# A change to a kernel

A Trainium2 kernel in Tile. Each change is traced through the code before it is run; then its result is given, and at the end why.

## The inputs

The reference program's inputs, by name, type and shape:

~~~text
x: float32 [4, 512, 288]
cond_1152: float32 [4, 288]
L0_cond_P: float32 [288, 64]
L0_cond_W: float32 [2016, 288]
L0_cond_b: float32 [2016]
L1_cond_W_qkv: float32 [288, 864]
L1_cond_b_qkv: float32 [864]
L1_cond_W_proj: float32 [288, 288]
L1_cond_b_proj: float32 [288]
L1_cond_W_fc1: float32 [288, 1152]
L1_cond_b_fc1: float32 [1152]
L1_cond_W_fc2: float32 [1152, 288]
L1_cond_b_fc2: float32 [288]
L1_cond_W_ada: float32 [288, 1728]
L1_cond_b_ada: float32 [1728]
L2_cond_w_qkv: float32 [288, 864]
L2_cond_b_qkv: float32 [864]
L2_cond_w_proj: float32 [288, 288]
L2_cond_b_proj: float32 [288]
L2_cond_qn_g: float32 [18]
L2_cond_qn_b: float32 [18]
L2_cond_kn_g: float32 [18]
L2_cond_kn_b: float32 [18]
L2_cond_w1: float32 [288, 1152]
L2_cond_b1: float32 [1152]
L2_cond_w2: float32 [1152, 288]
L2_cond_b2: float32 [288]
L2_cond_w_ada: float32 [288, 1728]
L2_cond_b_ada: float32 [1728]
L3_cond_w_adaln: float32 [288, 1728]
L3_cond_b_adaln: float32 [1728]
L3_cond_w_qkv: float32 [288, 864]
L3_cond_b_qkv: float32 [864]
L3_cond_w_proj: float32 [288, 288]
L3_cond_b_proj: float32 [288]
L3_cond_w_gate: float32 [288, 4]
L3_cond_w1: float32 [4, 288, 1152]
L3_cond_b1: float32 [4, 1152]
L3_cond_w2: float32 [4, 1152, 288]
L3_cond_b2: float32 [4, 288]
~~~

## The kernel

This version passes the check below. Parts that the changes do not touch are left out, as marked.

~~~python
import itertools
from contextlib import ExitStack
import concourse.bass as bass
import concourse.tile as tile
from concourse import mybir
from concourse._compat import with_exitstack
from concourse.masks import make_identity
F32 = mybir.dt.float32
AF = mybir.ActivationFunctionType
ALU = mybir.AluOpType
AX = mybir.AxisListType
PSUM = bass.MemoryType.PSUM
# ... lines 13 to 20 stand in the diff
D = 64
NSK = D * (D - 1) // 2
SQUARINGS = 16
ORDER = 10
SCALE = HD ** -0.5
DIAG = 1e-30
@with_exitstack
def cond_seq_kernel(ctx: ExitStack, tc: tile.TileContext, a: dict, out: bass.AP):
# ... lines 29 to 40 left out
    matmul, transpose = InOrder(nc.tensor).matmul, InOrder(nc.tensor).transpose
    dma = nc.sync.dma_start
    ctx.enter_context(nc.allow_non_contiguous_dma(reason="small vectors and padded heads"))
    const = ctx.enter_context(tc.tile_pool(name="const", bufs=1))
    wattn = ctx.enter_context(tc.tile_pool(name="wattn", bufs=2))
# ... lines 46 to 56 stand in the diff
    dma(P_in, a["L0_cond_P"].rearrange("(k p) d -> p k d", p=KP))
    cond = const.tile([B, C], F32, name="cond")
    nc.scalar.dma_start(cond, a["cond_1152"])
    x = []
    for b in range(B):
        xb = const.tile([128, NT, C], F32, name=f"x{b}")
        nc.scalar.dma_start(xb, a["x"][b].rearrange("(p j) c -> p j c", j=NT))
        x.append(xb)
    ident = const.tile([128, 128], F32, name="ident")
    make_identity(nc, ident)
    ones = const.tile([1, 128], F32, name="ones")
    nc.gpsimd.memset(ones, 1.0)
    eps6 = const.tile([128, 1], F32, name="eps6")
# ... lines 70 to 83 stand in the diff
        nc.gpsimd.affine_select(
            out=sumsel[:, g, 4 * g:4 * g + 4], in_=sumsel[:, g, 4 * g:4 * g + 4],
            compare_op=ALU.not_equal, fill=1.0, base=-HD,
            pattern=[[-HS, 4]], channel_multiplier=1,
# ... lines 88 to 149 stand in the diff
    nc.gpsimd.memset(scT[KP:KP + 1, KC - 1, :], 1.0)
    pt = pmm("p_sc")
    for k in range(KC):
        transpose(pt[:KP, k * B:(k + 1) * B], sc[:, k * KP:(k + 1) * KP], ident[:B, :B])
# ... lines 154 to 169 stand in the diff
        X = l0.tile([D, 2 * D], F32, name="X")
        At = l0.tile([D, C], F32, name="At")
        Wt = l0.tile([D, D], F32, name="Wt")
        pt = pmm("p_G")
        for k in range(KC):
            matmul(pt[:D, :D], P_in[:, k, :], P_in[:, k, :], start=(k == 0), stop=(k == KC - 1))
        nc.vector.scalar_tensor_tensor(X[:, :D], ident[:D, :D], DIAG, pt[:D, :D], ALU.mult, ALU.add)
        nc.vector.tensor_copy(X[:, D:], ident[:D, :D])
        pt = pmm("p_At")
        for k in range(KC):
            transpose(pt[:D, k * KP:(k + 1) * KP], P_in[:, k, :], ident[:KP, :KP])
        nc.vector.tensor_copy(Wt, pt[:D, :D])
        nc.scalar.copy(At, pt[:D, :C])
        minus = l0.tile([D, D], F32, name="minus")
        nc.gpsimd.memset(minus, -1.0)
        nc.gpsimd.affine_select(out=minus, in_=minus, compare_op=ALU.is_gt, fill=0.0, base=0,
                                pattern=[[-1, D]], channel_multiplier=1)
# ... lines 187 to 220 left out
        def skew_and_exp():
# ... lines 222 to 237 left out
            pv = pmm("p_v")
# ... lines 239 to 257 left out
            for h in range(2):
                r = slice(h * D, (h + 1) * D)
                nc.gpsimd.affine_select(out=up[r], in_=up[r], compare_op=ALU.is_gt, fill=0.0, base=0,
                                        pattern=[[0, 2], [1, D]], channel_multiplier=-1)
            for _ in range(2 * 20 - 1):
                yield
            pt = pmm("p_up")
# ... lines 265 to 269 left out
            S = l0.tile([128, 4, D], F32, name="S")
# ... lines 271 to 283 left out
            E = S
            for n in range(ORDER, 1, -1):
                p = products(f"p_ser{n}", S, E)
                yield
                E = l0w.tile([128, 4, D], F32, tag="E", name=f"ser{n}")
# ... lines 289 to 291 left out
            for n in range(SQUARINGS):
                p = products(f"p_sq{n}", E, E)
                yield
                E2 = l0w.tile([128, 4, D], F32, tag="E", name=f"sq{n}")
                dve(nc.vector.scalar_tensor_tensor(E2.rearrange("i m j -> i (m j)"), E.rearrange("i m j -> i (m j)"),
                                                   2.0, p, ALU.mult, ALU.add))
                E = E2
                yield
            Eb = l0.tile([D, B, D], F32, name="Eb")
            for b in range(B):
                nc.scalar.copy(Eb[:, b, :], E[(b % 2) * D:(b % 2 + 1) * D, 2 + b // 2, :])
            Rm.append(Eb)
        def modulations():
            md = l0.tile([128, C], F32, name="md")
            nc.gpsimd.memset(md, 0.0)
            was = {}
            def load(n):
                w, bias = (("L1_cond_W_ada", "L1_cond_b_ada"), ("L2_cond_w_ada", "L2_cond_b_ada"),
                           ("L3_cond_w_adaln", "L3_cond_b_adaln"))[n // 2]
                wa = was[n] = l0w.tile([KP + 1, KC, 3 * C], F32, tag="wa", name=f"wa{n}", bufs=2)
                cols = slice(n % 2 * 3 * C, (n % 2 + 1) * 3 * C)
                nc.scalar.dma_start(wa[0:KP], a[w][:, cols].rearrange("(k p) n -> p k n", p=KP))
                nc.scalar.dma_start(wa[KP:KP + 1, KC - 1, :], row(a[bias][cols]))
            for n in range(2):
                load(n)
            yield
# ... lines 318 to 324 stand in the diff
                    for s in range(3):
                        matmul(p[s * 32:s * 32 + B, :C], scT[0:kk(k), k, :],
                                         was[n][0:kk(k), k, s * C:(s + 1) * C], start=(k == 0), stop=(k == KC - 1))
                for s in range(2):
                    q = (2 * half + s) * 32
                    nc.scalar.copy(md[q:q + B], p[s * 32:s * 32 + B, :C])
                nc.scalar.copy(gr[:, half, :], p[64:64 + B, :C])
                dma(grow[(n * B):(n + 1) * B, :], gr[:, half, :])
                yield
                if n + 2 < 6:
                    load(n + 2)
# ... lines 336 to 344 stand in the diff
                yield
        def featT():
# ... lines 347 to 353 stand in the diff
        gram_step(0)
        for i in range(D):
            if i + 1 < D:
                gram_step(i + 1)
            next(main, None)
            sign_step(i)
            next(main, None)
            next(side, None)
            if i == 40:
                WA.append(load_attn(0, "L1_cond_W_qkv", "L1_cond_b_qkv", "L1_cond_W_proj", "L1_cond_b_proj"))
                WM.append(load_mlp(0, "L1_cond_W_fc1", "L1_cond_b_fc1", "L1_cond_W_fc2", "L1_cond_b_fc2"))
        for _ in main:
            pass
        for _ in side:
            pass
        E = Rm[0]
        dg = l0.tile([D, 4], F32, name="dg")
        norm, rnorm, sign4 = (dg[:, n:n + 1] for n in range(3))
        junk = l0.tile([D, D], F32, name="junk")
        nc.vector.scalar_tensor_tensor(junk, Nm, 2.0, ident[:D, :D], ALU.mult, ALU.mult, accum_out=norm)
        nc.vector.reciprocal(rnorm, norm)
        pt = pmm("p_E")
        transpose(pt[:D, :D], X[:, D:], ident[:D, :D])
        Em = l0.tile([D, D], F32, name="Em")
        nc.scalar.copy(Em, pt[:D, :D])
        pt = pmm("p_Q")
        matmul(pt[:D, :C], Em, At, start=True, stop=True)
        nc.vector.tensor_scalar_mul(QT, pt[:D, :C], rnorm)
        pt = pmm("p_U")
# ... lines 383 to 407 left out
    NB, LOOK = 3 * B, 10
    work = ctx.enter_context(tc.tile_pool(name="work", bufs=2))
    def normalize(l, part, b, after=None):
        while after is not None and after not in done:
            yield
        xn = []
        mv = work.tile([128, NT, 2], F32, tag="mv", name=f"mv{l}_{part}_{b}")
        for j in range(NT):
            s6 = work.tile([128, 6], F32, tag="s6", name=f"s6_{l}_{part}_{b}_{j}", bufs=4)
            vector.bn_stats(s6, x[b][:, j, :])
            vector.bn_aggr(mv[:, j, :], s6)
            yield
        r = work.tile([128, 2, NT], F32, tag="rstd", name=f"rstd{l}_{part}_{b}")
        y, t, var = r[:, 0, :], r[:, 1, :], mv[:, :, 1]
        scalar.activation(y, var, AF.Ln, bias=eps6)
        scalar.activation(y, y, AF.Exp, scale=-0.5)
        yield
        vector.scalar_tensor_tensor(t, var, 1e-6, y, ALU.add, ALU.mult)
        vector.tensor_mul(t, t, y)
        vector.tensor_scalar(t, t, -0.5, 1.5, ALU.mult, ALU.add)
# ... lines 428 to 434 stand in the diff
        XN[l, part, b] = xn
    XN, done = {}, set()
# ... lines 437 to 443 stand in the diff
        r = (2 * l + part) * B + b
        matmul(p[:, :C], ident[:6 * B, r:r + 1].to_broadcast([6 * B, 128]), grow, start=True, stop=True)
        t = work.tile([128, C], F32, tag="gate", name=f"gate{l}_{part}_{b}")
        scalar.copy(t, p[:, :C])
        return t
    def add_gated(l, part, b, j, src, g):
# ... lines 450 to 465 stand in the diff
    def mlp_out(l, b, j, gs, w2, b2):
        p = pmm(f"p_y{l}_{b}_{j}")
        for f in range(NF):
            matmul(p[:, :C], gs[f][:, j * 128:(j + 1) * 128], w2[:, f, :], start=(f == 0),
                             stop=(b2 is None and f == NF - 1))
        if b2 is not None:
            matmul(p[:, :C], ones, b2, start=False, stop=True)
        return p[:, :C]
    def preload():
        tc.keep_in_program_order(nc.scalar.preload_act_table_set("natural_log_exp_and_others"))
    def expert(e, pool=None):
# ... lines 477 to 588 stand in the diff
            dma(r, R.pop(n).rearrange("h (q c) -> (h q) c", c=64))
            yield
# ... lines 591 to 604 stand in the diff
            for _ in inverse:
                pass
            gt = gate(l, 0, b)
            yield 0.5
            for j in range(NT):
                p = pmm(f"p_o{n}_{j}")
                for g in range(NG):
                    matmul(p[:, :C], o[g][:, j * 128:(j + 1) * 128], WA[l][2][:, g, :],
                                     start=(g == 0), stop=(g == NG - 1))
                    if g == 1:
                        yield 0.98
                add_gated(l, 0, b, j, p[:, :C], gt)
                if j == NT - 1:
                    done.add(n)
# ... lines 619 to 627 stand in the diff
        def attend(n, fill, total, norms):
            left = 0.0
            for step in range(8 * NG):
                g, s = divmod(step, 8)
# ... lines 632 to 638 stand in the diff
                if s == 8 - 2 and G + 1 < NG * NB:
                    take_maxima(G + 1)
                if s % 2 == 0:
                    give_values()
# ... lines 643 to 652 stand in the diff
                pass
            for _ in norms:
                pass
        def give_values():
            if not ready:
                return
            G, c = ready.pop()
            if c == 0:
                PO[0] = pacc(f"p_av{G}")
            sum_values(G, PO[0], c, E[:2])
            del E[:2]
            if c == NT - 1:
                t = at.tile([128, T], F32, tag="o", name=f"o{G}", bufs=7)
                scalar.copy(t, PO[0])
                n, g = divmod(G, NG)
                O[n].append(t)
                if g == 0:
                    R[n] = scratch.tile([H, T], F32, tag="sd", name=f"sd{n}")
                dma(R[n][4 * g:4 * g + 4, :], t.rearrange("(h r) c -> h r c", r=HS)[:, HD])
        def weave(gens, order):
            for c in order:
                if c != ".":
                    next(gens["LI".index(c) if len(gens) > 1 else 0], None)
                yield
        def until_none(gen):
            for cost in gen:
# ... lines 679 to 723 stand in the diff
                WM.append(load_mlp(1, "L2_cond_w1", "L2_cond_b1", "L2_cond_w2", "L2_cond_b2"))
            if n == 2 * B:
                WM.append(expert(0))
        give_values()
        for _ in finish(NB - 1, invert(NB - 1)):
            pass
# ... lines 730 to 740 stand in the diff
        p = pacc("p_logit")
# ... lines 742 to 750 stand in the diff
        nc.vector.tensor_reduce(mx, lg, AX.X, ALU.max)
        ex = pool.tile([128, n16, NE], F32, name="ex")
        nc.vector.tensor_sub(ex, lg, mx.to_broadcast([128, n16, NE]))
        nc.scalar.activation(ex, ex, AF.Exp)
        rank = pool.tile([128, n16, NE], F32, name="rank")
        for e in range(NE):
            nc.gpsimd.memset(rank[:, :, e:e + 1], float(NE - 1 - e))
        cmp = pool.tile([128, n16, 1], F32, name="cmp")
        for i in range(NE):
            for e in range(i + 1, NE):
                nc.vector.tensor_tensor(cmp, lg[:, :, i:i + 1], lg[:, :, e:e + 1], ALU.is_ge)
                nc.vector.tensor_sub(rank[:, :, i:i + 1], rank[:, :, i:i + 1], cmp)
                nc.vector.tensor_add(rank[:, :, e:e + 1], rank[:, :, e:e + 1], cmp)
        cw = pool.tile([128, n16, NE], F32, name="cw")
        nc.vector.scalar_tensor_tensor(cw.rearrange("p n e -> p (n e)"), rank.rearrange("p n e -> p (n e)"),
                                       1.5, ex.rearrange("p n e -> p (n e)"), ALU.is_lt, ALU.mult)
        tot = pool.tile([128, n16, 1], F32, name="tot")
        nc.vector.tensor_reduce(tot, cw, AX.X, ALU.add)
        nc.vector.reciprocal(tot, tot)
        nc.vector.tensor_mul(cw, cw, tot.to_broadcast([128, n16, NE]))
        acc = []
        for b in range(B):
            p = pmm(f"p_cw{b}")
            for j in range(NT):
                transpose(p[:NE, j * 128:(j + 1) * 128], cw[:, b * NT + j, :], ident)
            cwT = pool2.tile([NE, T], F32, tag="cwT", name=f"cwT{b}")
            nc.scalar.copy(cwT, p[:NE, :])
            t = pool.tile([128, NT, C], F32, name=f"acc{b}")
            for j in range(NT):
                p = pmm(f"p_b2{b}_{j}")
                matmul(p[:, :C], cwT[:, j * 128:(j + 1) * 128], b2e, start=True, stop=True)
                nc.scalar.copy(t[:, j, :], p[:, :C])
# ... lines 783 to 794 stand in the diff
                                                   cw[:, n, e:e + 1], acc[b][:, j, :], ALU.mult, ALU.add)
                    if gt is not None:
                        add_gated(l, 1, b, j, acc[b][:, j, :], gt)
                if gt is not None:
                    dma(out[b].rearrange("(p j) c -> p j c", j=NT), x[b])
_INS = ['x', 'cond_1152', 'L0_cond_P', 'L0_cond_W', 'L0_cond_b',
        'L1_cond_W_qkv', 'L1_cond_b_qkv', 'L1_cond_W_proj', 'L1_cond_b_proj', 'L1_cond_W_fc1', 'L1_cond_b_fc1',
        'L1_cond_W_fc2', 'L1_cond_b_fc2', 'L1_cond_W_ada', 'L1_cond_b_ada',
        'L2_cond_w_qkv', 'L2_cond_b_qkv', 'L2_cond_w_proj', 'L2_cond_b_proj', 'L2_cond_qn_g', 'L2_cond_qn_b',
        'L2_cond_kn_g', 'L2_cond_kn_b', 'L2_cond_w1', 'L2_cond_b1', 'L2_cond_w2', 'L2_cond_b2', 'L2_cond_w_ada',
        'L2_cond_b_ada',
        'L3_cond_w_adaln', 'L3_cond_b_adaln', 'L3_cond_w_qkv', 'L3_cond_b_qkv', 'L3_cond_w_proj',
        'L3_cond_b_proj', 'L3_cond_w_gate', 'L3_cond_w1', 'L3_cond_b1', 'L3_cond_w2', 'L3_cond_b2']
_OUTS = [((4, 512, 288), 'float32')]
def kernel(**inputs):
# ... lines 810 to 812 left out
    from concourse import mybir as _mybir
    from concourse.bass_utils import run_bass_kernel_spmd as _run
# ... lines 815 to 821 left out
    for i, (shape, dtype) in enumerate(_OUTS):
        dt = _mybir.dt.from_np(_np.dtype(dtype))
        outs.append(nc.dram_tensor(f"out_{i}_dram", shape, dt, kind="ExternalOutput").ap())
# ... lines 825 to 828 left out
~~~

## The check

Each version is built for the chip and then run in the instruction-level simulator with its race detector on. The run must end, and the outputs must be finite and agree with the reference within bounds. A version can fail by a data race, a semaphore race, a deadlock, NaN or inf, wrong values, a read of memory that it has not written, or a refusal by the build. The simulator fills memory that was never written with NaN and refuses most reads of bytes that still belong to an earlier tile. Tile gives a tile its slot at its first write; tiles of one tag take their slots in the order in which the code first writes them, while other ready work may be reordered; a deadlock over slots is found when the kernel is built.

## Change 1, to the kernel above

~~~diff
--- before.py
+++ after.py
@@ -13,8 +13,14 @@
 B, T, C = 4, 512, 288
 NT = 4
 KC, KP = 3, 96
+KW, TAIL, STRIPS = 2, 32, 3
 H, HD, HS = 16, 18, 32
+VS = HD + 1
 NG = 4
+HP = 7
+QP = HP * HD
+QK = 2 * C
+NQ = -(-QK // QP)
 FF = 1152
 NF = FF // 128
 NE = 4
@@ -46,11 +52,11 @@
     wmlp = ctx.enter_context(tc.tile_pool(name="wmlp", bufs=1))
     ps = ctx.enter_context(tc.tile_pool(name="ps", bufs=2, space=PSUM))
     def pmm(name):
-        return ps.tile([128, 512], F32, tag="mm", name=name)
+        return ps.tile([128, 512], F32, tag="mm", name=name, bufs=3)
     def pbig(name):
         return ps.tile([128, 2, 512], F32, tag="big", name=name)
     def pacc(name):
-        return ps.tile([128, 512], F32, tag="acc", name=name)
+        return ps.tile([128, 512], F32, tag="acc", name=name, bufs=1)
     def row(v):
         return v.rearrange("(o n) -> o n", o=1)
     P_in = const.tile([KP, KC, D], F32, name="P_in")
@@ -70,14 +76,6 @@
     nc.gpsimd.memset(eps6, 1e-6)
     eps5 = const.tile([128, 1], F32, name="eps5")
     nc.gpsimd.memset(eps5, 1e-5)
-    bcast = const.tile([H, NG, 128], F32, name="bcast")
-    nc.gpsimd.memset(bcast, 0.0)
-    nc.gpsimd.affine_select(
-        out=bcast.rearrange("m g (h r) -> m g h r", r=HS),
-        in_=bcast.rearrange("m g (h r) -> m g h r", r=HS),
-        compare_op=ALU.not_equal, fill=1.0, base=0,
-        pattern=[[-4, NG], [-1, 4], [0, HS]], channel_multiplier=1,
-    )
     sumsel = const.tile([128, NG, H], F32, name="sumsel")
     nc.gpsimd.memset(sumsel, 0.0)
     for g in range(NG):
@@ -88,62 +86,87 @@
         )
     ones18 = const.tile([128, 1], F32, name="ones18")
     nc.vector.tensor_reduce(ones18, sumsel[:, 0, 0:4], AX.X, ALU.add)
-    def head_mask(t, width, val):
-        nc.gpsimd.memset(t, val)
-        for base, mult in ((0, 1), (HD - 1, -1)):
-            nc.gpsimd.affine_select(
-                out=t, in_=t, compare_op=ALU.is_ge, fill=0.0, base=base,
-                pattern=[[-mult * HS, 4], [0, width]], channel_multiplier=mult,
-            )
-    varsel = const.tile([128, 4, HS], F32, name="varsel")
-    head_mask(varsel, HS, 1.0 / HD)
-    def feat_tile(pool, name):
-        t = pool.tile([KP + 1, KC, T], F32, name=name)
-        nc.gpsimd.memset(t[KP:KP + 1, KC - 1, :], 1.0)
-        return t
-    hT = [feat_tile(const, f"hT{i}") for i in range(2)]
+    varsel = const.tile([QP, HP, HD], F32, name="varsel")
+    nc.gpsimd.memset(varsel, 1.0 / HD)
+    for base, mult in ((0, 1), (HD - 1, -1)):
+        nc.gpsimd.affine_select(
+            out=varsel, in_=varsel, compare_op=ALU.is_ge, fill=0.0, base=base,
+            pattern=[[-mult * HD, HP], [0, HD]], channel_multiplier=mult,
+        )
+    hT = [const.tile([128, KW + 1, T], F32, name=f"hT{i}") for i in range(2)]
     def kk(k):
         return KP + 1 if k == KC - 1 else KP
-    def mm_c(o, lhs, rhs):
-        for k in range(KC):
-            matmul(o, lhs(k, kk(k)), rhs(k, kk(k)), start=(k == 0), stop=(k == KC - 1))
+    def strip(i):
+        return slice(i * TAIL, (i + 1) * TAIL)
     WA, WM = [], []
     def load(t, src):
         tc.keep_in_program_order(dma(t, src))
+    def load_features(t, src):
+        load(t[:, 0:KW, :], src[0:KW * 128].rearrange("(k p) n -> p k n", p=128))
+        for i in range(STRIPS):
+            load(t[strip(i), KW, :], src[KW * 128:])
     def load_attn(l, w_qkv, b_qkv, w_proj, b_proj):
         w_qkv, b_qkv, w_proj, b_proj = a[w_qkv], a[b_qkv], a[w_proj], a[b_proj]
-        wqk = wattn.tile([KP + 1, KC, 2, H, HS], F32, tag="wqk", name=f"wqk{l}")
-        nc.gpsimd.memset(wqk.rearrange("p k s h r -> p (k s h r)"), 0.0)
-        nc.gpsimd.memset(wqk[KP:KP + 1, KC - 1, 1, :, HD:HD + 1], 1.0)
-        wv = wattn.tile([KP + 1, KC, C], F32, tag="wv", name=f"wv{l}")
+        wqk = wattn.tile([128, KW + 1, QK], F32, tag="wqk", name=f"wqk{l}")
+        load_features(wqk, w_qkv[:, 0:QK])
+        wv = wattn.tile([128, KW + 1, C], F32, tag="wv", name=f"wv{l}")
+        load_features(wv, w_qkv[:, QK:])
+        brow = wattn.tile([1, QK], F32, tag="brow", name=f"brow{l}", bufs=1)
+        load(brow, row(b_qkv[0:QK]))
+        bv = wattn.tile([128, NG, HS], F32, tag="bv", name=f"bv{l}", bufs=1)
+        nc.gpsimd.memset(bv, 0.0)
         wp = wattn.tile([128, NG, C], F32, tag="wp", name=f"wp{l}")
         nc.gpsimd.memset(wp, 0.0)
-        for s in range(2):
-            cols = slice(s * C, (s + 1) * C)
-            for k in range(KC):
-                load(wqk[0:KP, k, s, :, 0:HD],
-                     w_qkv[k * KP:(k + 1) * KP, cols].rearrange("p (h d) -> p h d", d=HD))
-            load(wqk[KP:KP + 1, KC - 1, s, :, 0:HD], row(b_qkv[cols]).rearrange("o (h d) -> o h d", d=HD))
-        load(wv[0:KP], w_qkv[:, 2 * C:3 * C].rearrange("(k p) n -> p k n", p=KP))
-        load(wv[KP:KP + 1, KC - 1, :], row(b_qkv[2 * C:3 * C]))
         w4 = w_proj.rearrange("(g h d) n -> h d g n", g=NG, d=HD)
+        b4 = b_qkv[QK:].rearrange("(g h d o) -> h d g o", g=NG, d=HD, o=1)
         for h in range(4):
             load(wp[h * HS:h * HS + HD], w4[h])
+            load(bv[h * HS:h * HS + HD, :, HD:HD + 1], b4[h])
         load(wp[HD:HD + 1, 0, :], row(b_proj))
-        return wqk, wv, wp
+        return wqk, wv, wp, brow, bv
+    def to_columns(name, r):
+        p = pmm(f"p_{name}")
+        for m in range(NQ):
+            w = min(QP, QK - m * QP)
+            matmul(p[0:w, m:m + 1], r[:, m * QP:m * QP + w], ones[:, 0:1], start=True, stop=True)
+        t = const.tile([QP, NQ], F32, name=name)
+        scalar.copy(t[:, 0:NQ - 1], p[0:QP, 0:NQ - 1])
+        scalar.copy(t[0:w, NQ - 1:NQ], p[0:w, NQ - 1:NQ])
+        return t
+    def prepare_attn(l):
+        wqk, wv, wp, brow, bv = WA[l]
+        if l == 1:
+            for t, n in ((wqk.rearrange("p k (h d) -> p (k h) d", d=HD), 128),
+                         (brow.rearrange("p (h d) -> p h d", d=HD), 1)):
+                m = wattn.tile([n, t.shape[1], 1], F32, tag=f"wmean{n}", name=f"wmean{n}", bufs=1)
+                nc.vector.tensor_reduce(m, t, AX.X, ALU.add)
+                nc.gpsimd.tensor_scalar_mul(m, m, -1.0 / HD)
+                nc.gpsimd.tensor_add(t, t, m.to_broadcast(list(t.shape)))
+        else:
+            nc.gpsimd.tensor_scalar_mul(wqk[:, :, 0:C], wqk[:, :, 0:C], SCALE)
+            nc.gpsimd.tensor_scalar_mul(brow[:, 0:C], brow[:, 0:C], SCALE)
+    def prepare_attn2(l):
+        wqk, wv, wp, brow, bv = WA[l]
+        p = pmm(f"p_bv{l}")
+        for g in range(NG):
+            matmul(p[0:HS, :C], bv[:, g, :], wp[:, g, :], start=(g == 0), stop=(g == NG - 1))
+        vector.tensor_add(wp[0:HS, 0, :], wp[0:HS, 0, :], p[0:HS, :C])
+        QB[l] = to_columns(f"qkb{l}", brow)
+    QB = {}
     def load_mlp(l, w1, b1, w2, b2=None, pool=None):
         w1, b1, w2 = (a[v] if isinstance(v, str) else v for v in (w1, b1, w2))
         pool = pool or wmlp
-        t1 = pool.tile([KP + 1, KC, FF], F32, tag="w1", name=f"w1_{l}")
-        load(t1[0:KP], w1.rearrange("(k p) n -> p k n", p=KP))
-        load(t1[KP:KP + 1, KC - 1, :], row(b1))
+        t1 = pool.tile([128, KW + 1, FF], F32, tag="w1", name=f"w1_{l}")
+        load_features(t1, w1)
+        t4 = pool.tile([128, NF], F32, tag="b1", name=f"b1_{l}")
+        load(t4, b1.rearrange("(f p) -> p f", p=128))
         t2 = pool.tile([128, NF, C], F32, tag="w2", name=f"w2_{l}")
         load(t2, w2.rearrange("(f p) n -> p f n", p=128))
         if b2 is None:
-            return t1, t2, None
+            return t1, t2, None, t4
         t3 = pool.tile([1, C], F32, tag="b2", name=f"b2_{l}")
         load(t3, row(a[b2]))
-        return t1, t2, t3
+        return t1, t2, t3, t4
     sc = const.tile([B, C], F32, name="sc")
     nc.scalar.activation(sc, cond, AF.Silu)
     scT = const.tile([KP + 1, KC, B], F32, name="scT")
@@ -154,16 +177,15 @@
     nc.vector.tensor_copy(scT[0:KP].rearrange("p k b -> p (k b)"), pt[:KP, :KC * B])
     modT = []
     grow = const.tile([6 * B, C], F32, name="grow")
-    def to_featT(dst, b, src, scale=None, bias=None):
-        for k in range(KC):
+    def to_featT(dst, b, src, scale, bias, strips):
+        for k in range(KW + 1):
             p = pmm(f"p_t{b}_{k}")
+            w = 128 if k < KW else TAIL
             for j in range(NT):
-                transpose(p[:KP, j * 128:(j + 1) * 128], src[j][:, k * KP:(k + 1) * KP], ident)
-            if scale is None:
-                scalar.copy(dst[0:KP, k, :], p[:KP, :])
-            else:
-                scalar.activation(dst[0:KP, k, :], p[:KP, :], AF.Identity,
-                                     bias=bias[:, k, b:b + 1], scale=scale[:, k, b:b + 1])
+                transpose(p[:w, j * 128:(j + 1) * 128], src[j][:, k * 128:k * 128 + w], ident)
+            for i in range(1 if k < KW else strips):
+                r = slice(i * TAIL, i * TAIL + w)
+                scalar.activation(dst[r, k, :], p[:w, :], AF.Identity, bias=bias[r, k, b:b + 1], scale=scale[r, k, b:b + 1])
             yield
     with tc.tile_pool(name="l0", bufs=1) as l0, tc.tile_pool(name="l0w", bufs=2) as l0w, \
             tc.tile_pool(name="scratch", bufs=1, space=bass.MemoryType.DRAM) as scratch:
@@ -318,7 +340,8 @@
             for n in range(6):
                 l, half = divmod(n, 2)
                 if half == 0:
-                    mt = const.tile([KP, 4, KC, B], F32, name=f"modT{l}")
+                    mt = const.tile([128, 4, KW + 1, B], F32, name=f"modT{l}")
+                    nc.gpsimd.memset(mt, 0.0)
                     gr = l0w.tile([B, 2, C], F32, tag="gr", name=f"gr{l}", bufs=1)
                 p = pmm(f"p_mod{n}")
                 for k in range(KC):
@@ -336,9 +359,12 @@
                 yield
                 if half:
                     pt = pmm(f"p_modT{l}")
-                    for k in range(KC):
-                        transpose(pt[:KP, k * 128:(k + 1) * 128], md[:, k * KP:(k + 1) * KP], ident)
-                    nc.scalar.copy(mt, pt[:KP, :KC * 128].rearrange("p (k s r) -> p s k r", k=KC, r=32)[:, :, :, :B])
+                    for k in range(KW + 1):
+                        w = 128 if k < KW else TAIL
+                        transpose(pt[:w, k * 128:(k + 1) * 128], md[:, k * 128:k * 128 + w], ident)
+                        for i in range(1 if k < KW else STRIPS):
+                            nc.scalar.copy(mt[i * TAIL:i * TAIL + w, :, k, :],
+                                           pt[:w, k * 128:(k + 1) * 128].rearrange("p (s r) -> p s r", r=32)[:, :, :B])
                     for s in (1, 3):
                         nc.gpsimd.tensor_scalar_add(mt[:, s], mt[:, s], 1.0)
                     modT.append(mt)
@@ -347,7 +373,11 @@
             for b in range(B):
                 t = l0.tile([KP, KC, T], F32, name=f"xT{b}")
                 xT.append(t)
-                for _ in to_featT(t, b, [x[b][:, j, :] for j in range(NT)]):
+                for k in range(KC):
+                    p = pmm(f"p_t{b}_{k}")
+                    for j in range(NT):
+                        transpose(p[:KP, j * 128:(j + 1) * 128], x[b][:, j, k * KP:(k + 1) * KP], ident)
+                    scalar.copy(t[:, k, :], p[:KP, :])
                     yield
         Rm, xT = [], []
         main, side = skew_and_exp(), itertools.chain(featT(), modulations())
@@ -428,7 +458,7 @@
         vector.tensor_mul(y, y, t)
         yield
         for j in range(NT):
-            t = work.tile([128, C], F32, tag="xn", name=f"xn{l}_{part}_{b}_{j}", bufs=6)
+            t = work.tile([128, C], F32, tag="xn", name=f"xn{l}_{part}_{b}_{j}", bufs=8)
             vector.tensor_scalar(t, x[b][:, j, :], mv[:, j, 0:1], y[:, j:j + 1], ALU.subtract, ALU.mult)
             xn.append(t)
             yield
@@ -437,7 +467,7 @@
     def layernorm(l, part, b, dst, norm):
         for _ in norm:
             pass
-        for _ in to_featT(dst, b, XN.pop((l, part, b)), modT[l][:, 2 * part + 1], modT[l][:, 2 * part]):
+        for _ in to_featT(dst, b, XN.pop((l, part, b)), modT[l][:, 2 * part + 1], modT[l][:, 2 * part], 2 + part):
             yield 0.6
     def gate(l, part, b):
         p = pmm(f"p_gate{l}_{part}_{b}")
@@ -450,16 +480,23 @@
         t = work.tile([128, C], F32, tag="gated", name=f"gated{l}_{part}_{b}_{j}", bufs=3)
         vector.tensor_mul(t, src, g)
         nc.gpsimd.tensor_add(x[b][:, j, :], x[b][:, j, :], t)
-    def hidden(pool, tag, bufs, l, b, h, w1, func, between=lambda: None):
+    def hidden(pool, tag, bufs, l, b, h, w1, b1, func, between=lambda: None):
         gs = []
-        for f0 in range(0, NF, 2):
-            fs = range(f0, min(f0 + 2, NF))
+        for f0 in range(0, NF, 3):
             p = pbig(f"p_h{l}_{b}_{f0}")
-            for n, f in enumerate(fs):
-                mm_c(p[:, n, :], lambda k, m: w1[0:m, k, f * 128:(f + 1) * 128], lambda k, m: h[0:m, k, :])
-            t = pool.tile([128, 2, T], F32, tag=tag, name=f"hid{l}_{b}_{f0}", bufs=bufs)
-            scalar.activation(t[:, :len(fs), :], p[:, :len(fs), :], func)
-            gs += [t[:, n, :] for n in range(len(fs))]
+            p = [p[:, 0, :], p[:, 1, :], pmm(f"p_h{l}_{b}_{f0 + 2}")]
+            cols = [slice((f0 + i) * 128, (f0 + i + 1) * 128) for i in range(3)]
+            for i in range(3):
+                for k in range(KW):
+                    matmul(p[i], w1[:, k, cols[i]], h[:, k, :], start=(k == 0), stop=False)
+            for i in range(3):
+                matmul(p[i], w1[strip(i), KW, cols[i]], h[strip(i), KW, :], start=False, stop=True)
+            for i in range(3):
+                f = f0 + i
+                if f % 2 == 0:
+                    t = pool.tile([128, 2, T], F32, tag=tag, name=f"hid{l}_{b}_{f}", bufs=bufs)
+                scalar.activation(t[:, f % 2, :], p[i], func, bias=b1[:, f:f + 1])
+                gs.append(t[:, f % 2, :])
             if f0 == 0:
                 between()
         return gs
@@ -477,112 +514,130 @@
         return load_mlp(f"e{e}", a["L3_cond_w1"][e], a["L3_cond_b1"][e], a["L3_cond_w2"][e], pool=pool)
     with tc.tile_pool(name="attn", bufs=2) as at, \
             tc.tile_pool(name="sums", bufs=2, space=bass.MemoryType.DRAM) as scratch:
-        p4 = at.tile([128, 4], F32, name="p4", bufs=1)
-        nc.gpsimd.memset(p4, 0.0)
-        for n, name in enumerate(("L2_cond_qn_g", "L2_cond_qn_b", "L2_cond_kn_g", "L2_cond_kn_b")):
-            for h in range(4):
-                load(p4[h * HS:h * HS + HD, n:n + 1], a[name].rearrange("(d o) -> d o", o=1))
-        nc.gpsimd.tensor_scalar_mul(p4[:, 0:2], p4[:, 0:2], SCALE)
-        nc.gpsimd.tensor_add(p4[:, 3:4], p4[:, 3:4], ones18)
-        V, M = [], []
+        gains = []
+        for n, name in enumerate(("n_g", "n_b")):
+            r = at.tile([1, 2, HD], F32, tag="r18", name=f"r{name}")
+            for s, w in enumerate(("L2_cond_q", "L2_cond_k")):
+                load(r[:, s, :], row(a[w + name]))
+            nc.gpsimd.tensor_scalar_mul(r[:, 0, :], r[:, 0, :], SCALE)
+            t = at.tile([128, 2, T], F32, tag="e", name=f"rr{name}", bufs=6)[0:1].rearrange("p s n -> p (s n)")[:, 0:QK]
+            for s in range(2):
+                nc.gpsimd.tensor_copy(t[:, s * C:(s + 1) * C].rearrange("p (h d) -> p h d", d=HD),
+                                      r[:, s:s + 1, :].to_broadcast([1, H, HD]))
+            gains.append(to_columns(f"q{name}", t))
+        Q, K = [], []
         for i in range(2):
-            t = at.tile([128, NT, H, HS], F32, name=f"V{i}", tag=f"V{i}", bufs=1)
-            nc.gpsimd.memset(t.rearrange("p j h r -> p (j h r)"), 0.0)
-            nc.gpsimd.memset(t[:, :, :, HD:HD + 1], 1.0)
-            V.append(t)
+            t = at.tile([128, NG, T], F32, name=f"Q{i}", tag=f"Q{i}", bufs=1)
+            nc.gpsimd.memset(t, 0.0)
+            Q.append(t)
+            t = at.tile([128, NG, T], F32, name=f"K{i}", tag=f"K{i}", bufs=1)
+            nc.gpsimd.memset(t, 0.0)
+            nc.gpsimd.tensor_scalar_add(t, t, ones18)
+            K.append(t)
+        zero = scratch.tile([4, NG * T], F32, name="zero", tag="zero", bufs=1)
+        dma(zero, Q[0][0:4].rearrange("p g t -> p (g t)"))
+        V, VW, M = [], [], []
+        for i in range(2):
+            t = at.tile([128, NT, VS * H + HS - VS], F32, name=f"V{i}", tag=f"V{i}", bufs=1)
+            nc.gpsimd.memset(t.rearrange("p j n -> p (j n)"), 0.0)
+            v = t[:, :, 0:VS * H].rearrange("p j (h r) -> p j h r", r=VS)
+            for j in range(NT):
+                nc.gpsimd.memset(v[:, j, :, HD:VS], 1.0)
+            V.append(v)
+            VW.append(t)
             t = at.tile([128, NT, 4, HS], F32, name=f"M{i}", tag=f"M{i}", bufs=1)
             nc.gpsimd.memset(t, 0.0)
             M.append(t)
-        Q = [[None] * NG for _ in range(NB)]
-        K = [[None] * NG for _ in range(NB)]
         O = [[] for _ in range(NB)]
-        H2 = {}
-        def center_heads(wqk):
-            w = wqk.rearrange("p k s h r -> p (k s h) r")[:, :, 0:HD]
-            m = work.tile([KP + 1, KC * 2 * H, 1], F32, tag="wmean", name="wmean", bufs=1)
-            vector.tensor_reduce(m, w, AX.X, ALU.add)
-            nc.gpsimd.tensor_scalar_mul(m, m, -1.0 / HD)
-            nc.gpsimd.tensor_add(w, w, m.to_broadcast([KP + 1, KC * 2 * H, HD]))
         def project(n, norm):
             l, b = divmod(n, B)
-            wqk, wv, _ = WA[l]
-            h = hT[n % 2]
+            wqk, wv = WA[l][:2]
+            h = hT[0]
             yield from layernorm(l, 0, b, h, norm)
-            def qk_tiles(g):
-                raw = []
-                for s in range(2):
-                    p = pmm(f"p_qk{n}_{s}_{g}")
-                    for k in range(KC):
-                        m = kk(k)
-                        matmul(p, wqk[0:m, k, s, 4 * g:4 * g + 4, :].rearrange("p h r -> p (h r)"),
-                               h[0:m, k, :], start=(k == 0), stop=(k == KC - 1))
-                        if k < KC - 1:
-                            yield 0.86
-                    t = at.tile([128, T], F32, tag=f"qk{s}", name=f"qk{n}_{s}_{g}", bufs=6)
+            qd = scratch.tile([2 * H, HD, T], F32, tag="qd", name=f"qd{n}")
+            flat = qd.rearrange("h d t -> (h d) t")
+            def qk_job(m):
+                w = min(QP, QK - m * QP)
+                cols = slice(m * QP, m * QP + w)
+                p = pmm(f"p_qk{n}_{m}")
+                def evict():
+                    bias = QB[l][0:w, m:m + 1]
+                    t = at.tile([QP, T], F32, tag="stage", name=f"stage{n}_{m}", bufs=3)[0:w]
                     if l != 1:
-                        (Q, K)[s][n][g] = t
-                        if s == 0:
-                            scalar.activation(t, p, AF.Copy, scale=SCALE)
-                        else:
-                            vector.tensor_copy(t, p)
+                        scalar.activation(t, p[0:w], AF.Identity, bias=bias)
+                    else:
+                        tmp = at.tile([128, 2, T], F32, tag="e", name=f"tmp{n}_{m}", bufs=6)
+                        sq, rs = tmp[0:w, 0, :], tmp[0:w, 1, :]
+                        scalar.activation(sq, p[0:w], AF.Square, bias=bias)
+                        vector.tensor_scalar(t, p[0:w], bias, None, ALU.add)
+                        yield 0.0
+                        pv = pmm(f"p_var{n}_{m}")
+                        matmul(pv[0:w], varsel.rearrange("p h d -> p (h d)")[0:w, 0:w], sq, start=True, stop=True)
+                        scalar.activation(rs, pv[0:w], AF.Ln, bias=eps5[0:w])
+                        scalar.activation(rs, rs, AF.Exp, scale=-0.5)
                         yield 0.86
-                        continue
-                    tmp = at.tile([128, 2, T], F32, tag="e", name=f"tmp{n}_{s}_{g}", bufs=6)
-                    raw.append((t, tmp[:, 0, :], tmp[:, 1, :]))
-                    vector.tensor_copy(t, p)
-                    scalar.activation(tmp[:, 0, :], p, AF.Square)
-                    yield 0.86
-                for s, (t, sq, rs) in enumerate(raw):
-                    p = pmm(f"p_var{n}_{s}_{g}")
-                    matmul(p, varsel.rearrange("p h r -> p (h r)"), sq, start=True, stop=True)
-                    scalar.activation(rs, p, AF.Ln, bias=eps5)
-                    scalar.activation(rs, rs, AF.Exp, scale=-0.5)
-                    yield 0.86
-                for s, (t, sq, rs) in enumerate(raw):
-                    vector.scalar_tensor_tensor(t, t, p4[:, 2 * s:2 * s + 1], rs, ALU.mult, ALU.mult)
-                    nc.gpsimd.tensor_scalar(t, t, p4[:, 2 * s + 1:2 * s + 2], None, ALU.add)
-                    (Q, K)[s][n][g] = t
-                    yield 0.1
-            def v_tile(j):
+                        vector.scalar_tensor_tensor(t, t, gains[0][0:w, m:m + 1], rs, ALU.mult, ALU.mult)
+                        nc.gpsimd.tensor_scalar(t, t, gains[1][0:w, m:m + 1], None, ALU.add)
+                    dma(flat[cols], t)
+                return p[0:w], 0.86, lambda k, r: (wqk[r, k, cols], h[r, k, :]), evict
+            def v_job(j):
                 p = pmm(f"p_v{n}_{j}")
-                mm_c(p[:, :C], lambda k, m: h[0:m, k, j * 128:(j + 1) * 128], lambda k, m: wv[0:m, k, :])
-                vector.tensor_copy(V[n % 2][:, j, :, 0:HD], p[:, :C].rearrange("p (h d) -> p h d", d=HD))
-                yield 1.47
-            for g in range(2):
-                yield from qk_tiles(g)
-            for j in range(NT):
-                yield from v_tile(j)
-            yield None
-            for g in range(2, NG):
-                yield from qk_tiles(g)
+                def evict():
+                    vector.tensor_copy(V[n % 2][:, j, :, 0:HD], p[:, :C].rearrange("p (h d) -> p h d", d=HD))
+                    yield from ()
+                return p[:, :C], 0.49, lambda k, r: (h[r, k, j * 128:(j + 1) * 128], wv[r, k, :]), evict
+            jobs = [(qk_job, m) for m in range(NQ)] + [(v_job, j) for j in range(NT)]
+            for i in range(0, len(jobs), 2):
+                pair = []
+                for job, arg in jobs[i:i + 2]:
+                    p, cost, operands, evict = job(arg)
+                    for k in range(KW):
+                        matmul(p, *operands(k, slice(0, 128)), start=(k == 0), stop=False)
+                        yield cost
+                    pair.append((p, operands, evict))
+                for q, (p, operands, evict) in enumerate(pair):
+                    matmul(p, *operands(KW, strip(q)), start=False, stop=True)
+                ev = [evict() or () for p, operands, evict in pair]
+                yield 0.95
+                for parts in itertools.zip_longest(*ev, fillvalue=0.0):
+                    yield sum(parts)
+                if i <= NQ - 1 < i + 2:
+                    src = qd.rearrange("(s g i) d t -> s i d g t", s=2, i=4)
+                    for s, t in enumerate((Q[n % 2], K[n % 2])):
+                        for q in range(4):
+                            dma(t[q * HS:q * HS + HD], src[s, q])
+                    dma(Q[n % 2].rearrange("(i r) g t -> i r (g t)", r=HS)[:, HD], zero)
+                    there.add(n)
+                    yield None
         def maxima(G, step):
             n, g = divmod(G, NG)
             j, hp = divmod(step, 2)
             p = pbig(f"p_s{G}_{step}")
             for i in range(2):
                 r = slice((2 * hp + i) * HS, (2 * hp + i + 1) * HS)
-                matmul(p[:, i, :], Q[n][g][r, j * 128:(j + 1) * 128], K[n][g][r, :], start=True, stop=True)
+                matmul(p[:, i, :], Q[n % 2][r, g, j * 128:(j + 1) * 128], K[n % 2][r, g, :], start=True, stop=True)
             vector.tensor_reduce(M[G % 2][:, j, 2 * hp:2 * hp + 2, HD:HD + 1], p, AX.X, ALU.max)
         def take_maxima(G):
             n, g = divmod(G, NG)
             p = pmm(f"p_m{G}")
             for j in range(NT):
                 transpose(p[:, j * 128:(j + 1) * 128], M[G % 2][:, j].rearrange("p h r -> p (h r)"), ident)
-            vector.tensor_sub(Q[n][g], Q[n][g], p)
+            vector.tensor_sub(Q[n % 2][:, g, :], Q[n % 2][:, g, :], p)
         def weigh(G, step):
             n, g = divmod(G, NG)
             c, hp = step // 2, 1 - step % 2
             p = pbig(f"p_st{G}_{step}")
             for i in range(2):
                 r = slice((2 * hp + i) * HS, (2 * hp + i + 1) * HS)
-                matmul(p[:, i, :], K[n][g][r, c * 128:(c + 1) * 128], Q[n][g][r, :], start=True, stop=True)
+                matmul(p[:, i, :], K[n % 2][r, g, c * 128:(c + 1) * 128], Q[n % 2][r, g, :], start=True, stop=True)
             e = at.tile([128, 2, T], F32, tag="e", name=f"e{G}_{step}", bufs=6)
             scalar.activation(e, p, AF.Exp)
             return e
         def sum_values(G, po, c, es):
             n, g = divmod(G, NG)
             for h in range(4):
-                matmul(po[h * HS:(h + 1) * HS, :], V[n % 2][:, c, 4 * g + h, :], es[1 - h // 2][:, h % 2, :],
+                v = (4 * g + h) * VS
+                matmul(po[h * HS:(h + 1) * HS, :], VW[n % 2][:, c, v:v + HS], es[1 - h // 2][:, h % 2, :],
                                  start=(c == 0), stop=(c == NT - 1))
         def invert(n):
             r = at.tile([128, 64], F32, tag="sums", name=f"sums{n}")
@@ -591,14 +646,19 @@
             vector.reciprocal(r, r)
             rd = scratch.tile([H, T], F32, tag="rd", name=f"rd{n}")
             dma(rd.rearrange("h (q c) -> (h q) c", c=64), r)
-            rb = at.tile([128, NG, T], F32, tag="rb", name=f"rb{n}", bufs=1)
+            rbs = []
             for g in range(NG):
+                rb = at.tile([128, T], F32, tag="rb", name=f"rb{n}_{g}", bufs=2)
                 for h in range(4):
-                    dma(rb[h * HS:(h + 1) * HS, g, :], rd[4 * g + h:4 * g + h + 1, :].to_broadcast([HS, T]))
-            yield
-            for g in range(NG):
-                vector.tensor_mul(O[n][g], O[n][g], rb[:, g, :])
-                yield
+                    dma(rb[h * HS:(h + 1) * HS, :], rd[4 * g + h:4 * g + h + 1, :].to_broadcast([HS, T]))
+                rbs.append(rb)
+                if g == 1:
+                    yield
+                if g >= 1:
+                    vector.tensor_mul(O[n][g - 1], O[n][g - 1], rbs[g - 1])
+                    yield
+            vector.tensor_mul(O[n][g], O[n][g], rbs[g])
+            yield
         def finish(n, inverse):
             l, b = divmod(n, B)
             o = O[n]
@@ -619,9 +679,9 @@
                 yield 0.98
         def mlp(n):
             l, b = divmod(n, B)
-            w1, w2, b2 = WM[l]
+            w1, w2, b2, b1 = WM[l]
             gt = gate(l, 1, b)
-            gs = hidden(at, "e", 6, l, b, H2.pop(n), w1, (AF.Gelu_apprx_tanh, AF.Gelu)[l], give_values)
+            gs = hidden(at, "e", 6, l, b, hT[1], w1, b1, (AF.Gelu_apprx_tanh, AF.Gelu)[l], give_values)
             preload()
             for j in range(NT):
                 add_gated(l, 1, b, j, mlp_out(l, b, j, gs, w2, b2), gt)
@@ -632,7 +692,7 @@
                 G = NG * n + g
                 ahead, mstep = divmod(8 * G + s + LOOK, 8)
                 if ahead < NG * NB:
-                    while Q[ahead // NG][ahead % NG] is None or K[ahead // NG][ahead % NG] is None:
+                    while ahead // NG not in there:
                         next(fill)
                     maxima(ahead, mstep)
                 E.append(weigh(G, s))
@@ -643,10 +703,10 @@
                 left += total / (8 * NG) + (0.5 if s % 2 else -0.5)
                 next(norms, None)
                 while left > 0:
-                    cost = next(fill, None)
-                    if cost is None:
+                    cost = next(fill, "end")
+                    if cost == "end":
                         break
-                    left -= cost
+                    left -= cost or 0.0
                 if s % 2:
                     ready.append((G, s // 2))
             for _ in fill:
@@ -679,45 +739,52 @@
                 if cost is None:
                     return
                 yield cost
-        E, ready, PO, R = [], [], [None], {}
+        E, ready, PO, R, there = [], [], [None], {}, set()
+        prepare_attn(0)
         pinned[0] = True
         preload()
-        P = [project(0, normalize(0, 0, 0))]
+        prepare_attn2(0)
+        first = project(0, normalize(0, 0, 0))
+        for _ in first:
+            pass
+        norm = normalize(0, 0, 1)
         for t in range(LOOK):
-            while Q[0][t // 8] is None or K[0][t // 8] is None:
-                next(P[0])
             maxima(*divmod(t, 8))
             if t == 8:
                 take_maxima(0)
-            next(P[0], None)
+            next(norm, None)
         for n in range(NB):
             l, b = divmod(n, B)
             last = n and divmod(n - 1, B)
-            fill, side, total = [P[n]], [], 10.3 + (3.9 if l == 1 else 0.0)
+            fill, side, total = [], [], 0.0
+            if n == 1 or n == B + 1:
+                WA.append(load_attn(l + 1, *(("L2_cond_w_qkv", "L2_cond_b_qkv", "L2_cond_w_proj", "L2_cond_b_proj"),
+                                             ("L3_cond_w_qkv", "L3_cond_b_qkv", "L3_cond_w_proj", "L3_cond_b_proj"))[l]))
+            if n == 2 or n == B + 2:
+                prepare_attn(l + 1)
             if n + 1 < NB:
-                norm = normalize((n + 1) // B, 0, (n + 1) % B)
-                side.append(norm)
+                new = project(n + 1, norm)
+                fill.append(until_none(new))
+                total += 15.3 + (4.5 if (n + 1) // B == 1 else 0.0)
             if n:
                 inverse = invert(n - 1)
-                side = [weave([norm, inverse], "ILLILLLLIIIILLL")] if n + 1 < NB else [weave([inverse], "I..I....IIII")]
+                side.append(weave([inverse], "I..I....IIII"))
                 fill.append(finish(n - 1, inverse))
                 total += 8.3
             if n + 1 < NB:
-                P.append(project(n + 1, norm))
-                fill.append(until_none(P[n + 1]))
-                total += 18.0 + (3.9 if (n + 1) // B == 1 else 0.0)
+                fill.append(new)
+                total += 5.7
             if n and last[0] < 2:
-                norm = normalize(last[0], 1, last[1], n - 1)
+                norm2 = normalize(last[0], 1, last[1], n - 1)
+                side.append(norm2)
+                fill.append(layernorm(last[0], 1, last[1], hT[1], norm2))
+                total += 1.8
+            if n + 2 < NB:
+                norm = normalize((n + 2) // B, 0, (n + 2) % B)
                 side.append(norm)
-                H2[n - 1] = hT[n % 2]
-                fill.append(layernorm(last[0], 1, last[1], H2[n - 1], norm))
-                total += 1.8
-            if n == 1 or n == B + 1:
-                WA.append(load_attn(l + 1, *(("L2_cond_w_qkv", "L2_cond_b_qkv", "L2_cond_w_proj", "L2_cond_b_proj"),
-                                             ("L3_cond_w_qkv", "L3_cond_b_qkv", "L3_cond_w_proj", "L3_cond_b_proj"))[l]))
-                if l == 0:
-                    center_heads(WA[1][0])
             attend(n, itertools.chain(*fill), total, itertools.chain(*side))
+            if n == 2 or n == B + 2:
+                prepare_attn2(l + 1)
             if 1 <= n <= 2 * B:
                 mlp(n - 1)
             if n == B:
@@ -730,11 +797,11 @@
         pinned[0] = False
     l, n16 = 2, B * NT
     with tc.tile_pool(name="moe", bufs=1) as pool, tc.tile_pool(name="moe2", bufs=2) as pool2:
-        wg = pool.tile([KP, KC, NE], F32, name="wg")
-        load(wg, a["L3_cond_w_gate"].rearrange("(k p) e -> p k e", p=KP))
+        wg = pool.tile([128, KW + 1, NE], F32, name="wg")
+        load_features(wg, a["L3_cond_w_gate"])
         b2e = pool.tile([NE, C], F32, name="b2e")
         load(b2e, a["L3_cond_b2"])
-        hT += [feat_tile(pool, f"hT{i}") for i in range(2, B)]
+        hT += [pool.tile([128, KW + 1, T], F32, name=f"hT{i}") for i in range(2, B)]
         for b in range(B):
             for _ in layernorm(l, 1, b, hT[b], normalize(l, 1, b)):
                 pass
@@ -742,9 +809,10 @@
         for b in range(B):
             for j in range(NT):
                 n = b * NT + j
-                for k in range(KC):
-                    matmul(p[:, n * NE:(n + 1) * NE], hT[b][0:KP, k, j * 128:(j + 1) * 128],
-                                     wg[:, k, :], start=(k == 0), stop=(k == KC - 1))
+                for k in range(KW + 1):
+                    r = slice(0, 128 if k < KW else TAIL)
+                    matmul(p[:, n * NE:(n + 1) * NE], hT[b][r, k, j * 128:(j + 1) * 128],
+                                     wg[r, k, :], start=(k == 0), stop=(k == KW))
         lg = pool.tile([128, n16, NE], F32, name="lg")
         nc.vector.tensor_copy(lg.rearrange("p n e -> p (n e)"), p[:, :n16 * NE])
         mx = pool.tile([128, n16, 1], F32, name="mx")
@@ -783,12 +851,12 @@
             acc.append(t)
         weights = WM[-1]
         for e in range(NE):
-            t1, t2, _ = weights
+            t1, t2, _, t4 = weights
             if e + 1 < NE:
                 weights = expert(e + 1, wmlp if e % 2 else pool)
             for b in range(B):
                 gt = gate(l, 1, b) if e == NE - 1 else None
-                gs = hidden(pool, "hid", 7, f"e{e}", b, hT[b], t1, AF.Gelu_apprx_tanh)
+                gs = hidden(pool, "hid", 7, f"e{e}", b, hT[b], t1, t4, AF.Gelu_apprx_tanh)
                 for j in range(NT):
                     n = b * NT + j
                     nc.vector.scalar_tensor_tensor(acc[b][:, j, :], mlp_out(f"e{e}", b, j, gs, t2, None),
~~~

### Trace

1. Inventory, in the diff's order.
- Constants: KW=2, TAIL=32, STRIPS=3, VS=19, HP=7, QP=126, QK=576, NQ=5.
- PSUM tags: `mm` 2→3 bufs, `acc` 2→1.
- `bcast` and `head_mask` go; `varsel` becomes [126,7,18]; `hT` becomes [128,3,T] with no ones row.
- `load_features`, `load_attn`, `to_columns`, `prepare_attn`, `prepare_attn2`, `load_mlp`: weights in 128-row planes plus a tail plane in strips; the memset of `wqk` goes.
- `to_featT` writes strips; `modT` becomes [128,4,3,B] with a memset; `featT` inlines its own transposes; `xn` has 8 bufs.
- `hidden`: three banks per trip, bias through the activation.
- Attention: persistent Q/K, a `qd` DRAM bounce, `VW` windows, paired `project`, per-group `rb`, a new schedule.
- MoE: gate weights, `hT` and `hidden` follow the new layout.

2. PSUM banks. One `mm` or `acc` tile is 512×4 = 2048 B, one bank; `big` is two. New total: 3 + 2·2 + 1 = 8, the old 2 + 4 + 2 = 8. It fits the 8 banks.

3. Does `hidden` stall on slots? Per trip it takes one `big` and one `mm`, and all are evicted before the next trip's tiles. NF=9 gives f0 = 0, 3, 6. `between()` runs after the evictions of trip 0. The `t` tile is made at even f: 0, 2, 4, 6, 8; f=3 uses the one made at f=2, still bound. Five tiles fit in 6 or 7 bufs.

4. Could `hidden`'s tail matmuls collide? Strips 0, 1, 2 are row tiles 0, 32, 64, and they go to `p[0]`, `p[1]`, `p[2]`, three different banks. The Trainium skill's page on PSUM forbids different row tiles in one bank at once; here each has its own, so that question is answered. The first matmul of each group has `start=(k == 0)` and clears its own bank only.

5. Strips of the activations. `to_featT` writes k=0,1 on 128 partitions and, at k=2, `strips` copies of 32. Attention passes 2+0 = 2, and `strip(q)` there has q at most 1. MLP and MoE pass 2+1 = 3, and `hidden` uses i up to 2. Features: 2·128 + 32 = 288 = C. Every row of hT that a matmul reads is written. `bias[r, k, ...]` reads `mt` at partitions up to 96 in plane 2, written by the STRIPS copies.

6. `mt` whole-tile reads. `nc.gpsimd.tensor_scalar_add(mt[:, s], mt[:, s], 1.0)` covers 128 partitions and k=0..2, while the copies write only partitions 0..95 of k=2. The new `nc.gpsimd.memset(mt, 0.0)` supplies partitions 96..127.

7. The same question for the weights: who writes plane 2, partitions 96..127, of `wqk`? The tile is `[128, KW + 1, QK]` = [128,3,576]. `load_features` does
 `load(t[:, 0:KW, :], ...)`, which is planes 0 and 1 on all 128 partitions, then
 `for i in range(STRIPS): load(t[strip(i), KW, :], src[KW * 128:])`.
 i=0 writes partitions 0..31, i=1 32..63, i=2 64..95. The source is rows 256..287, 32 rows, so shapes agree. Partitions 96..127 of plane 2 get nothing. The old `nc.gpsimd.memset(wqk.rearrange(...), 0.0)` is deleted, and no other printed line writes `wqk` before `prepare_attn`.

8. Who reads those bytes? `to_columns` touches only `brow`; `qk_job` reads `wqk[r, k, cols]` with r = 0..127 at k<2 and a strip at k=2, so the matmuls avoid them. But `prepare_attn(0)` takes the else branch:
 `nc.gpsimd.tensor_scalar_mul(wqk[:, :, 0:C], wqk[:, :, 0:C], SCALE)`.
 This reads all 128 partitions and all three planes: 32 partitions × 288 floats of plane 2 were never written. `wattn` is opened among the first pools and layer 0's `wqk` is the first tile of its tag, so no earlier `wqk` supplied data. The simulator holds NaN there. The product is again NaN in rows that no matmul uses, so outputs need not be affected; the illegal read itself is the fault.

9. Could the read be hidden by slot history? For l=1 the second buffer is new, and `nc.vector.tensor_reduce(m, t, AX.X, ALU.add)` with n=128 again covers partitions 96..127 of plane 2, followed by a GpSimd add of the same extent. For l=2 the tag has 2 bufs, so the tile takes layer 0's slot; those rows still hold layer 0's bytes, and `prepare_attn(2)` reads them with the same full slice. That is a read of an earlier tile's data. So all three layers meet the hazard, on any schedule.

10. Other new partial tiles. `to_columns`: the last column has w = 576−504 = 72, the copy is split to `t[0:w, NQ - 1:NQ]`, and readers use `[0:w, m:m+1]` with the same w. `w1` and `wg` have the same unwritten tail rows, but are read only by strip or `r`. `bv` and `wp` are memset whole. Each closes.

11. Q and K. Both are zeroed; K rows HD of each 32 get 1 through `ones18`. Per n, DMAs fill 18 rows of each quarter and `zero` resets row HD of Q, so the maxima of an earlier n do not remain. `take_maxima` then subtracts across 128 rows, all initialised.

12. `VW` windows: head 15 begins at 15·19 = 285 and ends at 317, the width 304+13. Output rows 19..31 of each head carry neighbours' values, finite, and meet zero rows of `wp`. Row 18 of `wp` plane 0 gets the projected `bv` bias, and the normalised ones row there is 1.

13. `project` slots: a pair holds 2 `mm` tiles; for l=1 both are read by `Square` and `tensor_scalar` in their first eviction step, before `p_var` tiles are requested in the second. With 3 bufs this progresses. The `None` falls at i=4 after its evictions, so `until_none` leaves no half-finished pair.

14. Space: `wqk` shrinks (12 KiB to 6.75 KiB per buffer) and `rb` shrinks, while Q and K take 32 KiB against 24 KiB of old `qk` slots. A full total cannot be formed, since lines are left out; nothing printed points to overflow.

15. Weighing. Steps 7–9 give a certain fault: the scaling in `prepare_attn(0)` is expected to be met first, a read of never-written SBUF at `wqk[96:128, 2, 0:288]`. It would show as an uninitialised read (NaN in the operand), with layer 2's stale read behind it. The forecast is G; a NaN label is the nearest alternative.

Verdict before the run: it reads memory that it has not written, or goes out of bounds (chance of passing: 8 in 100).

### Result

The version read memory that it had not written, or went out of bounds.

~~~text
RuntimeError: Attempt to read data for sbuf tensor wqk0_1349 (id: 149) accessed memory that's partially uninitialized
~~~

## Trying a fix

Steps 7 to 9 found this: `wqk0` is layer 0's tile, and the partly uninitialised bytes are `wqk[96:128, 2, 0:288]`. A repair can write those rows; doing so once in `load_attn` serves both branches of `prepare_attn` and all three layers.

~~~diff
--- before.py
+++ after.py
@@ -110,4 +110,5 @@
         wqk = wattn.tile([128, KW + 1, QK], F32, tag="wqk", name=f"wqk{l}")
         load_features(wqk, w_qkv[:, 0:QK])
+        nc.gpsimd.memset(wqk[strip(STRIPS), KW, :], 0.0)
         wv = wattn.tile([128, KW + 1, C], F32, tag="wv", name=f"wv{l}")
         load_features(wv, w_qkv[:, QK:])
~~~

`strip(STRIPS)` is partitions 96 to 127, so the memset and the three strip loads cover plane `KW` whole, and planes 0 and 1 are loaded whole. The zeros stay zero under scaling and centring, and no matmul reads them. No tile grows. `w1`, `wv` and `wg` are read only in written rows. The main risk is a second fault in the new `project` schedule or the `qd` bounce, which the first run never reached. Chance of passing: 70 in 100.

The patched version passed the check.

The run confirms that the strip memset removes the reported read, and the outputs agree; the patched version was not run on a chip. It cures the fault by writing the rows, at the price of a small part of the deleted memset, once per layer. The unwritten rows span columns 0 to 575; the `0:288` in the try is only what the scaling reads. `wv`, `w1` and `wg` need no such line.

## Why change 1 failed

The rule that decides the case is the check's own: a float32 elementwise or reducing operation, or a matmul, may read only memory that the version has written, even where no result uses what it reads. It binds the elementwise and reducing operations of `prepare_attn` as much as the matmuls.

In the passing kernel `nc.gpsimd.memset(wqk.rearrange("p k s h r -> p (k s h r)"), 0.0)` covered the whole tile, so `center_heads` could read all of it. On a chip these operations stay within each partition, and `qk_job` reads plane 2 only through `strip(q)` with q at most 1, so the garbage would reach no result (not run).

The trace in hindsight. The forecast was right, and by the real cause. Steps 7 and 8 decided it.

Step 12 is false in "Output rows 19..31 of each head carry neighbours' values": head 15 starts at 285, so its rows 19 to 31 are columns 304 to 316, the zeroed pad. That changes nothing in the finding. Step 8 is false in "`to_columns` touches only `brow`": the line `gains.append(to_columns(f"q{name}", t))` also passes it the gain rows; neither is `wqk`, so the finding stands.

Step 9's reads for layers 1 and 2 were not reached in the failing version. The patched version still makes them, over rows that `load_attn` has now written for each layer. Its pass also settles the doubts closed in steps 2 to 6 and 10 to 13, and the space left open in step 14, for the build and simulator.

To carry over. When a change deletes a whole-tile memset and fills the tile by strips, compare the partitions each plane receives with those that every elementwise or reducing operation reads, not only with those the matmuls read.
